# A change to a kernel

A Trainium2 kernel in raw Bass. Each change is traced through the code before it is run; then its result is given, and at the end why.

## The inputs

From the reference program:

~~~python
kernel_name = 'mk_seq_postln_d1_jaxref_r4_f0de2a'
~~~

The reference program's inputs, by name, type and shape:

~~~text
L0_attn_x: float32 [4, 1024, 256]
L0_attn_time_decay: float32 [256]
L0_attn_time_mix_k: float32 [256]
L0_attn_time_mix_v: float32 [256]
L0_attn_time_mix_r: float32 [256]
L0_attn_time_mix_g: float32 [256]
L0_attn_W_r: float32 [256, 256]
L0_attn_W_k: float32 [256, 256]
L0_attn_W_v: float32 [256, 256]
L0_attn_W_g: float32 [256, 256]
L0_attn_W_o: float32 [256, 256]
L0_attn_ln_gamma: float32 [256]
L0_attn_ln_beta: float32 [256]
L0_ffn_w_gate: float32 [704, 256]
L0_ffn_w_up: float32 [704, 256]
L0_ffn_w_down: float32 [256, 704]
~~~

## The kernel

This version passes the check below. Parts that the changes do not touch are left out, as marked.

~~~python
from contextlib import ExitStack
import concourse.bass as bass
from concourse import mybir
F32 = mybir.dt.float32
F32R = mybir.dt.float32r
I32 = mybir.dt.int32
ALU = mybir.AluOpType
ACT = mybir.ActivationFunctionType
AX = mybir.AxisListType
P = 128
B, T, C = 4, 1024, 256
HEADS, D = 16, 16
HID = 704
BLK = 16
KC = C // P
TPB = T // P
MID = P // 2 - 1
NH = (HID + P - 1) // P
HPAD = NH * P
HH = HID // 2
QUADS = HEADS // 4
EPS = 1e-5
TWO_UP = 0x40800000
ROUND_UP = 0x0B400000
ROUND = 1.5 * 2.0 ** 22
BELOW = 1.0 - 2.0 ** -23
R, V, G, K = range(4)
XR = 8
SAFE_DECAY = 1.0
SCAN = 6
FFN = 1
LAG_MAX = 7 + FFN
TAB, LN, LN2, QN = 11, 8, 4, 7
class Tile:
    def __init__(self, b, c, back=0):
        self.b, self.c, self.back = b, c, back
    def count(self, per_tile, more):
        value = self.affine(per_tile * TPB, per_tile * self.c + more)
        return min(value, per_tile * B * TPB) if isinstance(value, int) else value
    def first(self):
        return isinstance(self.b, int) and self.b == 0 and self.c == 0
    def affine(self, per_batch, more):
        return self.b * per_batch + (more + per_batch * self.back)
def wait(eng, sem, value):
    if isinstance(value, int) and value <= 0:
        return
    eng.wait_ge(sem, value)
def tile_at(b, c):
    def tile(lag):
        if isinstance(b, int):
            g = b * TPB + c - lag
            return Tile(g // TPB, g % TPB) if 0 <= g < B * TPB else None
        return Tile(b, (c - lag) % TPB, (c - lag) // TPB)
    return tile
def run_tiles(eng, step, looped, ahead=0, early=None):
    def whole(tile, c=None):
        step(tile)
        if early and c is not None:
            early(c)
# ... lines 60 to 71 left out
def turn_at(stage, general):
    return 0 if general else (2, 3, 4)[stage]
def either_path(eng, flag, run):
    too_fast = eng.value_load(flag[0:1, 0:1], min_val=0, max_val=1)
    with eng.If(too_fast == 0):
        run(False)
    with eng.If(too_fast == 1):
        run(True)
def build(nc, x, time_decay, mix_k, mix_v, mix_r, mix_g, w_r, w_k, w_v, w_g, w_o, gamma, beta,
          w_gate, w_up, w_down, out):
    with ExitStack() as ctx:
        def sb(name, shape, dt=F32):
            return ctx.enter_context(nc.sbuf_tensor(name, shape, dt))[:]
        def sem(name):
            return ctx.enter_context(nc.semaphore(name))
        bank = [ctx.enter_context(nc.psum_tensor(f"bank{i}", [P, 512], F32))[:] for i in range(8)]
        B_T, B_PA, B_PB, B_S0, B_S1, B_O, B_GATE, B_UP = bank
        w_bank = (B_GATE, B_UP)
        s_bank = (B_PA, B_PB, B_S0, B_S1)
        ident = sb("ident", [P, P])
        block = sb("block", [P, P])
# ... lines 93 to 112 left out
        half_decay = sb("half_decay", [P, KC, 2 * D])
        gamma_b = sb("gamma_b", [P, C])
        beta_b = sb("beta_b", [P, C])
        proj_t = sb("proj_t", [P, 5, KC, C])
        late = sb("late", [P, 4 * HID + HH])
        gu_in = late[:, 0:2 * NH * C].rearrange("p (i j c) -> p i j c", i=2, j=NH)
# ... lines 119 to 147 left out
        state = sb("state", [P, 2, KC, 2 * D])
        attn = sb("attn", [P, 2, KC, P])
        u1 = sb("u1", [P, C])
        u = sb("u", [P, C])
        x1 = sb("x1", [P, TPB, C])
# ... lines 153 to 157 left out
        stats = sb("stats", [P, 3, 6])
        mv = sb("mv", [P, 3, 2])
        veps = sb("veps", [P, 3])
        rstd = sb("rstd", [P, 3])
# ... lines 162 to 190 left out
        x_tr, r_v_done, g_k_done, v_tr, s_done = (sem("x_tr"), sem("r_v_done"), sem("g_k_done"),
                                                 sem("v_tr"), sem("s_done"))
        o_done, u_done, wo_done, xq_tr, gu_done = (sem("o_done"), sem("u_done"), sem("wo_done"),
                                                  sem("xq_tr"), sem("gu_done"))
        h_tr, down_done = sem("h_tr"), sem("down_done")
# ... lines 196 to 200 left out
        x_mean, y_mean = sem("x_mean"), sem("y_mean")
        s_moved, sig_ready, xq_t_ready, h_t_ready = (sem("s_moved"), sem("sig_ready"),
                                                    sem("xq_t_ready"), sem("h_t_ready"))
        s_masked, gate_pow_ready, rstd_ready, rstd2_ready = (
            sem("s_masked"), sem("gate_pow_ready"), sem("rstd_ready"), sem("rstd2_ready"))
        xb_ready, state_ready, xq_ready, hq_ready = (sem("xb_ready"), sem("state_ready"),
                                                    sem("xq_ready"), sem("hq_ready"))
        shifted, mixed, kd_ready, attn_ready, s_added, s_half_ready = (
            sem("shifted"), sem("mixed"), sem("kd_ready"), sem("attn_ready"), sem("s_added"),
            sem("s_half_ready"))
        ln_step, xquant_step, hid_step, hquant_step, ln2_step = (
            sem("ln_step"), sem("xquant_step"), sem("hid_step"), sem("hquant_step"), sem("ln2_step"))
        y_ready, xq_copied = sem("y_ready"), sem("xq_copied")
        gu_hi_ready, gu_lo_ready = sem("gu_hi_ready"), sem("gu_lo_ready")
# ... lines 215 to 218 left out
        def heads(ap):
            return bass.AP(tensor=ap.tensor, offset=ap.offset,
                           ap=[list(ap.ap[0]), [4 * D, HEADS // 2], [3 * D, 2], [1, D]])
        def kd_pair(slot, pair):
            a = kd[:, slot, 64 * pair:64 * pair + 64]
            return bass.AP(tensor=a.tensor, offset=a.offset,
                           ap=[list(a.ap[0]), [3 * D, 2], [1, D]])
        def blocks(ap, n):
            return ap.rearrange("p (a k) -> p a k", a=n)
        def per_block(ap, n):
            return ap[:, 0:n].unsqueeze(2).broadcast_to([ap.shape[0], n, BLK])
# ... lines 230 to 237 left out
        def _(sp):
# ... lines 239 to 242 left out
            sp.dma_start(td, time_decay.rearrange("(k p) -> p k", p=P),
                         allow_slow_non_contiguous=True).then_inc(small_in, 16)
            sp.dma_start(gamma_b, gamma.partition_broadcast(P)).then_inc(small_in, 16)
            sp.dma_start(beta_b, beta.partition_broadcast(P)).then_inc(small_in, 16)
            for c in range(2):
# ... lines 248 to 257 left out
            def step(tile):
                t = tile(-2)
                if t is not None:
                    wait(sp, xb_ready, t.count(1, 1 - XR))
                    sp.dma_start(x_tok[:, t.c, :], x_rows[t.count(1, 0)]).then_inc(x_in[t.c], 16)
                t = tile(7 + FFN)
                if t is not None:
                    wait(sp, y_ready, t.count(1, 1))
                    sp.dma_start(out_rows[t.count(1, 0)], y_out[:, t.c % 2, :]
                                 ).then_inc(y_stored[t.c % 2], 16)
# ... lines 268 to 271 left out
        def _(pool):
# ... lines 273 to 290 left out
            def rstd_of(t, i, general):
                wait(pool, ln_step if i < 2 else ln2_step, t.count(LN if i < 2 else LN2,
                                                                  (3, 8, 4)[i]))
                if i:
# ... lines 295 to 297 left out
                if i:
                    ready = x_norm_ready if i == 1 else rstd2_ready
                    wait(pool, (rstd_ready, x_rstd, y_rstd)[i], t.count(1, 1))
                    if general:
                        g.tensor_tensor(nmr[:, i:i + 1], mv[:, i, 0:1], rstd[:, i:i + 1], ALU.mult
                                        ).then_inc((rstd_ready, x_mean, y_mean)[i], 1)
                        wait(pool, (rstd_ready, x_mean, y_mean)[i], t.count(1, 1))
                        g.tensor_tensor(nmr[:, i:i + 1], nmr[:, i:i + 1], minus, ALU.mult
                                        ).then_inc(ready, 1)
                    else:
                        g.tensor_scalar(nmr[:, i:i + 1], mv[:, i, 0:1], rstd[:, i:i + 1], -1.0,
                                        ALU.mult, ALU.mult).then_inc(ready, 1)
            def mask(t, q):
                wait(pool, s_moved, t.count(QUADS, q + 1))
                a = scores[:, t.c % 2, 4 * q:4 * q + 4, :]
                g.affine_select(out=a, in_=a, compare_op=ALU.is_ge, fill=0.0, base=0,
                                pattern=[[0, 4], [1, P]], channel_multiplier=-1
                                ).then_inc(s_masked, 1)
            def scale_x(t, general):
                if t is not None:
                    wait(pool, xquant_step, t.count(QN, QN))
                    wait(pool, xq_tr, t.count(1, 1 - (2 if general else TPB)))
                    nb = C // BLK
                    g.tensor_tensor(blocks(xq[:, t.c], nb), blocks(x_grid, nb),
                                    per_block(x_scale, nb), ALU.mult).then_inc(xq_ready, 1)
            def step(tile, general):
# ... lines 324 to 343 left out
                if t is not None:
                    wait(pool, x_in[t.c], t.affine(16, 16))
                    wait(pool, ln_step, t.count(LN, 5 - 2 * LN))
                    g.tensor_tensor(xb[:, t.c % 2], x_tok[:, t.c], beta_b, ALU.add
                                    ).then_inc(xb_ready, 1)
# ... lines 349 to 368 left out
            def dequantize(n):
                w = pieces[n]
                rows, cols = w.shape
                a = q_grid[0:rows, n % 2, 0:cols]
                pool.wait_ge(q_step[n % 2], QN * (n // 2 + 1))
                nb = cols // BLK
                g.tensor_tensor(blocks(w, nb), blocks(a, nb),
                                per_block(q_scale[0:rows, n % 4], nb), ALU.mult).then_inc(q_ready, 1)
            def pad_hidden():
                pool.wait_ge(q_ready, len(pieces))
                g.memset(hq[:, :, HID:HPAD], 0.0).then_inc(zeroed, 1)
                pool.wait_ge(zeroed, 3)
            def early(c):
                if c == 0:
                    for n in range(len(pieces)):
                        dequantize(n)
                    pad_hidden()
# ... lines 386 to 388 left out
            def run(general):
                if general:
                    g.memset(half_pow, 0.5).then_inc(pow_reset, 1)
                run_tiles(pool, lambda tile: step(tile, general), general,
                          early=early if general else None)
# ... lines 394 to 396 left out
        def _(act):
# ... lines 398 to 404 left out
            def move_x(t):
                wait(act, x_tr, t.count(1, 1))
                wait(act, mixed, t.count(4, -4))
                s.copy(x_t[:, t.c % 2, :, 1:P + 1],
                       B_T[:, 0:C].rearrange("p (k n) -> p k n", k=KC)).then_inc(x_moved, 1)
                wait(act, x_moved, t.count(1, 1))
                prev = x_t[:, t.c % 2, :, 2:3] if t.c == 0 else x_t[:, (t.c + 1) % 2, :, P:P + 1]
                s.copy(x_t[:, t.c % 2, :, 0:1], prev).then_inc(x_t_ready, 1)
# ... lines 413 to 416 left out
            for p in range(4):
                rows = slice(32 * p, 32 * p + 32)
                s.copy(half_decay[rows], B_S0[rows, 0:C].rearrange("p (k n) -> p k n", k=KC)[:, :, rows]
                       ).then_inc(tabs_moved, 1)
            act.wait_ge(zeroed, 2)
            for i in range(5):
                act.wait_ge(w_tr, i + 1)
                s.copy(proj_t[:, i].rearrange("p k c -> p (k c)"), w_bank[i % 2]).then_inc(w_moved, 1)
            def move_gate_up(m):
                n = 5 + 4 * m
                wait(act, gu_lo_ready, KC * m)
                for k in range(KC):
                    for lo, hi in ((0, 512), (512, HID)):
                        act.wait_ge(w_tr, n + 1)
                        cols = slice(m * HID + lo, m * HID + hi)
                        s.copy(gu_hi[:, k, cols], w_bank[n % 2][:, 0:hi - lo]).then_inc(gu_hi_ready, 1)
                        s.copy(gu_full[:, k, lo:hi], w_bank[n % 2][:, 0:hi - lo]
                               ).then_inc(w_moved, 1)
                        n += 1
            def move_down():
                for j in range(NH):
                    act.wait_ge(w_tr, 13 + j + 1)
                    rows = min(P, HID - j * P)
                    s.copy(down_t[0:rows, j], w_bank[(13 + j) % 2][0:rows, 0:C]).then_inc(w_moved, 1)
            def early(c, general):
                for m in range(2):
                    if c == turn_at(m, general):
                        move_gate_up(m)
                if c == turn_at(2, general):
                    move_down()
            def score(t, q):
                wait(act, s_done, t.count(QUADS, q + 1))
                wait(act, o_done, t.count(1, -1))
                src = s_bank[q].rearrange("p (h n) -> p h n", h=4)
                s.copy(scores[:, t.c % 2, 4 * q:4 * q + 4, :], src).then_inc(s_moved, 1)
            def gate(t, i):
                wait(act, gu_done, t.count(2, i + 1))
                wait(act, hid_step, t.count(2, i - 1))
                s.activation(sig_h[:, i], B_GATE[:, 0:HH], ACT.Silu).then_inc(sig_ready, 1)
            def normalised(dst, src, i, sem):
                s.activation(dst, src, ACT.Identity, bias=nmr[:, i:i + 1], scale=rstd[:, i:i + 1]
                             ).then_inc(sem, 1)
            def step(tile, general):
                o_used, u_used = (attn_ready, attn_ready) if general else (o_done, u_done)
                ffn, x_slots = (0, 4) if general else (FFN, TPB)
                t = tile(0)
# ... lines 463 to 471 left out
                if t is not None:
# ... lines 473 to 475 left out
                    if not general:
                        wait(act, s_done, t.count(QUADS, -QUADS))
                        for par in range(2):
                            s.activation(r_par[:, t.c % 2, :, par],
# ... lines 480 to 514 left out
                if t is not None:
                    wait(act, x_norm_ready, t.count(1, 1))
                    wait(act, ln_step, t.count(LN, LN))
                    wait(act, ln2_step, t.count(LN2, 1 - x_slots * LN2))
                    wait(act, xquant_step, t.count(QN, 4 - x_slots * QN))
# ... lines 520 to 528 left out
        def _(pe):
            t_ = nc.tensor
            def transpose_x(t, general):
                wait(pe, x_in[t.c], t.affine(16, 16))
                wait(pe, x_moved, t.count(1, 0))
                wait(pe, v_tok_ready, t.count(1, -1))
                wait(pe, xq_t_ready, t.count(1, -5 - (0 if general else FFN)))
                for k in range(KC):
                    mm = t_.transpose(B_T[:, k * P:(k + 1) * P],
                                      x_tok[:, t.c, k * P:(k + 1) * P], ident)
                mm.then_inc(x_tr, 1)
            pe.wait_ge(const_step, 6)
            transpose_x(Tile(0, 0), False)
            pe.wait_ge(exceeds_ready, 1)
            t_.matmul(B_PB[0:1, 0:KC], ones[:, 0:1], exceeds, start=True, stop=True
                      ).then_inc(exceeds_sum, 1)
            pe.wait_ge(tab_step, 8)
            for k in range(KC):
                mm = t_.transpose(B_O[:, k * P:(k + 1) * P], ipow_t[:, k], ident)
            mm.then_inc(ipow_tr, 1)
            pe.wait_ge(tab_step, TAB)
            for k in range(KC):
                mm = t_.matmul(B_S0[:, k * P:(k + 1) * P], block, diag[:, k],
                               start=True, stop=True)
            mm.then_inc(block_mm, 1)
            pe.wait_ge(w_loaded, 16 * 5)
            def room(n):
                wait(pe, w_moved, n - 1)
            for n in range(5):
                room(n)
                for k in range(KC):
                    for m in range(KC):
                        mm = t_.transpose(w_bank[n % 2][:, k * C + m * P:k * C + (m + 1) * P],
                                          w_in[:, n, m, k * P:(k + 1) * P], ident)
                mm.then_inc(w_tr, 1)
            def turn_gate_up(m):
                pe.wait_ge(q_ready, 3 * (m + 1))
                n = 5 + 4 * m
                for k in range(KC):
                    for lo, hi in ((0, 4), (4, NH)):
                        room(n)
                        for j in range(lo, hi):
                            rows = min(P, HID - j * P)
                            mm = t_.transpose(w_bank[n % 2][:, (j - lo) * P:(j - lo) * P + rows],
                                              gu_in[0:rows, m, j, k * P:(k + 1) * P],
                                              ident[0:rows, 0:rows])
                        mm.then_inc(w_tr, 1)
                        n += 1
            def turn_down():
                pe.wait_ge(q_ready, len(pieces))
                for j in range(NH):
                    n = 13 + j
                    room(n)
                    rows = min(P, HID - j * P)
                    for m in range(KC):
                        mm = t_.transpose(w_bank[n % 2][0:rows, m * P:(m + 1) * P],
                                          down_in[:, m, j * P:j * P + rows], ident)
                    mm.then_inc(w_tr, 1)
            def early(c, general):
                for stage, turn in enumerate((lambda: turn_gate_up(0), lambda: turn_gate_up(1),
                                              turn_down)):
                    if c == turn_at(stage, general):
                        if c >= 4:
                            pe.wait_ge(ln_step, LN * (c - 4) + 4)
                        turn()
                        pe.wait_ge(w_moved, (9, 13, 13 + NH)[stage])
                        if stage == 2:
                            pe.wait_ge(gu_lo_ready, 4)
            pe.wait_ge(w_moved, 5)
            pe.wait_ge(tabs_moved, 5)
            def scores_of(t):
                wait(pe, rv_ready, t.count(1, 2))
                wait(pe, r_par_ready, t.count(2, 4))
                wait(pe, tanh_ready, t.count(1, 2))
                wait(pe, kd_ready, t.count(1, 2))
                wait(pe, ln2_step, t.count(LN2, 1 - (5 + FFN) * LN2))
                wait(pe, h_t_ready, t.count(2, -8 - 2 * FFN))
                wait(pe, s_moved, t.count(QUADS, 0))
                for hf in range(KC):
                    for q in range(QUADS):
                        rows = slice(32 * q, 32 * q + 32)
                        mm = t_.matmul(s_bank[q][:, hf * 256:hf * 256 + 256],
                                       rv[rows, t.c % 4, 1, hf],
                                       r_par[rows, t.c % 2, hf].rearrange("p r n -> p (r n)"),
                                       start=True, stop=True, skip_group_check=True)
                        if hf == KC - 1:
                            mm.then_inc(s_done, 1)
            def sums_of(t):
                wait(pe, kd_ready, t.count(1, 1))
                wait(pe, v_tok_ready, t.count(1, 1))
                wait(pe, attn_ready, t.count(1, 0))
                wait(pe, s_added, t.affine(TPB - 1, t.c))
                for hf in range(KC):
                    for p in range(4):
                        rows = slice(32 * p, 32 * p + 32)
                        mm = t_.matmul(B_O[rows, 256 + 32 * hf:256 + 32 * hf + 32],
                                       v_tok[:, t.c % 4, hf * P + 32 * p:hf * P + 32 * p + 32],
                                       kd_pair(t.c % 4, 4 * hf + p),
                                       start=True, stop=True, skip_group_check=True)
                mm.then_inc(u_done, 1)
                if t.c:
                    wait(pe, state_ready, t.affine(TPB - 1, t.c))
                    for hf in range(KC):
                        for p in range(4):
                            rows = slice(32 * p, 32 * p + 32)
                            t_.matmul(B_O[rows, hf * P:(hf + 1) * P], state[rows, t.c % 2, hf],
                                      rv[rows, t.c % 4, 0, hf], start=(hf == 0), stop=False,
                                      skip_group_check=True)
            def outs_of(t):
                wait(pe, s_masked, t.count(QUADS, QUADS))
                for i in range(4):
                    hf, par = i // 2, i % 2
                    for q in range(QUADS):
                        row = 32 * q
                        h = 8 * hf + 2 * q + par
                        mm = t_.matmul(B_O[row:row + 32, hf * P:(hf + 1) * P],
                                       kd[:, t.c % 4, 32 * h:32 * h + 32], scores[:, t.c % 2, 4 * q + i],
                                       start=(t.c == 0 and i == 0), stop=(par == 1),
                                       skip_group_check=True)
                mm.then_inc(o_done, 1)
            def gate_up(t, i, ffn):
                if i == 0:
                    wait(pe, xq_t_ready, t.count(1, 1))
                    wait(pe, ln_step, t.count(LN, LN * (1 + ffn) + 4))
                wait(pe, sig_ready, t.count(2, i))
                wait(pe, hid_step, t.count(2, i))
                for b, o in ((B_GATE, 0), (B_UP, HID)):
                    parts = [(x, w, k) for x, w in ((xq_hi, gu_hi), (xq_hi, gu_lo), (xq_lo, gu_hi))
                             for k in range(KC)]
                    for n, (x, w, k) in enumerate(parts):
                        mm = t_.matmul(b[:, 0:HH], x[:, t.c % 2, k], w[:, k, o + i * HH:o + (i + 1) * HH],
                                       start=(n == 0), stop=(n == len(parts) - 1))
                mm.then_inc(gu_done, 1)
            def project_g(t):
                for m in range(KC):
                    for k in range(KC):
                        t_.matmul(B_PB[:, m * P:(m + 1) * P], proj_t[:, G, k, m * P:(m + 1) * P],
                                  mix[:, t.c % 2, G, k], start=(k == 0), stop=(k == KC - 1))
            def project_r_v(t, general):
                ffn = 0 if general else FFN
                wait(pe, mixed, t.count(4, 4))
                if not general:
                    wait(pe, h_t_ready, t.count(2, -10 - 2 * ffn))
                    wait(pe, s_moved, t.count(QUADS, 2 - 2 * QUADS))
                    wait(pe, tanh_ready, t.count(1, 0))
                    wait(pe, kd_ready, t.count(1, 0))
                    project_g(t)
                wait(pe, ln2_step, t.count(LN2, 1 - (6 + ffn) * LN2))
                wait(pe, h_t_ready, t.count(2, -10 - 2 * ffn))
                wait(pe, rv_ready, t.count(1, 0))
                if not general:
                    wait(pe, r_par_ready, t.count(2, 0))
                    wait(pe, s_moved, t.count(QUADS, 2 - 2 * QUADS))
                wait(pe, tanh_ready, t.count(1, 0))
                wait(pe, kd_ready, t.count(1, 0))
                for i in (R, V):
                    for m in range(KC):
                        for k in range(KC):
                            o = (i * KC + m) * P
                            mm = t_.matmul(B_PA[:, o:o + P], proj_t[:, i, k, m * P:(m + 1) * P],
                                           mix[:, t.c % 2, i, k], start=(k == 0), stop=(k == KC - 1))
                mm.then_inc(r_v_done, 1)
            def project_g_k(t, general):
                if general:
                    project_g(t)
                    for m in range(KC):
                        for k in range(KC):
                            mm = t_.matmul(B_PB[:, C + m * P:C + (m + 1) * P],
                                           proj_t[:, K, k, m * P:(m + 1) * P],
                                           mix[:, t.c % 2, K, k], start=(k == 0), stop=(k == KC - 1))
                else:
                    for k in range(KC):
                        mm = t_.matmul(B_PB[:, C:2 * C], mix[:, t.c % 2, K, k], proj_t[:, K, k],
                                       start=(k == 0), stop=(k == KC - 1))
                mm.then_inc(g_k_done, 1)
            def spread_heads(t):
                for hf in range(KC):
                    with pe.Fori(0, D) as j:
                        wait(pe, rv_ready, t.count(1, 1))
                        pe.wait_ge(scan_step, t.count(SCAN * KC * D, SCAN * D * hf) + SCAN * j + 2)
                        for b, i in ((B_S0, 1), (B_S1, 0)):
                            mm = t_.matmul(b[:, 0:P], select, rv[:, t.c % 4, i, hf], start=True, stop=True)
                        mm.then_inc(spread, 1)
            def step(tile, general):
                ffn = 0 if general else FFN
                t = tile(4)
                if t is not None and general:
                    spread_heads(t)
                t = tile(0)
                if t is not None and not t.first():
                    transpose_x(t, general)
                t = tile(4)
                if t is not None:
                    wait(pe, attn_ready, t.count(1, 1))
                    wait(pe, sig_ready, t.count(2, -2 - 2 * ffn))
                    wait(pe, ln_step, t.count(LN, 4 - LN))
                    for k in range(KC):
                        mm = t_.matmul(B_GATE[:, 0:C], attn[:, t.c % 2, k], proj_t[:, 4, k],
                                       start=(k == 0), stop=(k == KC - 1))
                    mm.then_inc(wo_done, 1)
                t = tile(5 + ffn)
                if t is not None:
                    wait(pe, xq_ready, t.count(1, 1))
                    wait(pe, v_tok_ready, t.count(1, 4 + ffn))
                    wait(pe, xq_t_ready, t.count(1, 0))
                    wait(pe, x_moved, t.count(1, 6 + ffn))
                    for k in range(KC):
                        mm = t_.transpose(B_T[:, k * P:(k + 1) * P],
                                          xq[:, t.c, k * P:(k + 1) * P], ident)
                    mm.then_inc(xq_tr, 1)
                t = tile(1)
                if t is not None:
                    project_r_v(t, general)
                    project_g_k(t, general)
                t = None if general else tile(3)
                if t is not None:
                    sums_of(t)
                    outs_of(t)
                t = None if general else tile(2)
                if t is not None:
                    scores_of(t)
                t = tile(5 + ffn)
                if t is not None:
                    gate_up(t, 0, ffn)
                t = tile(6 + ffn)
                if t is not None:
                    wait(pe, hq_ready, t.count(1, 1))
                    wait(pe, rv_ready, t.count(1, 6 + ffn))
                    if not general:
                        wait(pe, r_par_ready, t.count(2, 12 + 2 * ffn))
                        wait(pe, s_moved, t.count(QUADS, (4 + ffn) * QUADS + 2))
                    wait(pe, tanh_ready, t.count(1, 6 + ffn))
                    wait(pe, kd_ready, t.count(1, 6 + ffn))
                    wait(pe, ln2_step, t.count(LN2, 1 - LN2))
                    for j in range(NH):
                        b = B_PA if j < 4 else B_PB
                        mm = t_.transpose(b[:, (j % 4) * P:(j % 4 + 1) * P],
                                          hq[:, t.c % 2, j * P:(j + 1) * P], ident)
                    mm.then_inc(h_tr, 1)
                t = tile(1)
                if t is not None:
                    wait(pe, rv_ready, t.count(1, 1))
                    wait(pe, x_moved, t.count(1, 2))
                    wait(pe, xq_t_ready, t.count(1, -3 - ffn))
                    wait(pe, v_tok_ready, t.count(1, 0))
                    for k in range(KC):
                        mm = t_.transpose(B_T[:, k * P:(k + 1) * P], rv[:, t.c % 4, 1, k], ident)
                    mm.then_inc(v_tr, 1)
                t = tile(5 + ffn)
                if t is not None:
                    gate_up(t, 1, ffn)
                t = tile(6 + ffn)
                if t is not None:
                    for j in range(NH):
                        if j in (0, 4):
                            wait(pe, h_t_ready, t.count(2, 1 + j // 4))
                        mm = t_.matmul(B_PA[:, 0:C], hq_t[:, t.c % 2, j], down_t[:, j],
                                       start=(j == 0), stop=(j == NH - 1))
                    mm.then_inc(down_done, 1)
            pe.wait_ge(flag_ready, 2)
            either_path(pe, flag, lambda general: run_tiles(
                pe, lambda tile: step(tile, general), general,
                early=lambda c: early(c, general)))
        @blk.vector
        def _(dve):
            v = nc.vector
            def settle_dve(n):
                v.memset(idle[0:1, 4 + n:5 + n], 0.0)
            def chained(ins, sem, value):
                ins.then_inc(sem, 1)
                wait(dve, sem, value)
            def grid(k, src, dst, nb, scale, inv, mag, sem, at):
                rows = src.shape[0]
                s3, d3, m = blocks(src, nb), blocks(dst, nb), mag[0:rows, 0:nb * BLK]
                sc, iv = scale[0:rows, 0:nb], inv[0:rows, 0:nb]
                if k:
                    wait(dve, sem, at(k))
                if k == 0:
                    ins = v.tensor_reduce(sc, s3, AX.X, ALU.max, apply_absolute_value=True)
                elif k == 1:
                    ins = v.tensor_scalar(sc, sc, 1.0 / 6.0, 1e-12, ALU.mult, ALU.max)
                elif k == 2:
                    ins = v.reciprocal(iv, sc)
                elif k == 3:
                    ins = v.scalar_tensor_tensor(d3, s3, -BELOW, per_block(inv[0:rows], nb),
                                                 ALU.mult, ALU.mult)
                elif k == 4:
                    ins = v.tensor_scalar(m.bitcast(I32), dst.bitcast(I32), TWO_UP, ROUND_UP,
                                          ALU.bitwise_and, ALU.bitwise_or)
                elif k == 5:
                    ins = v.scalar_tensor_tensor(dst, m, ROUND, dst, ALU.max, ALU.add)
                else:
                    ins = v.scalar_tensor_tensor(dst, m, ROUND, dst, ALU.max, ALU.subtract)
                ins.then_inc(sem, 1)
            dve.wait_ge(edecay_done, 1)
            v.tensor_scalar(exceeds, edecay, SAFE_DECAY, None, ALU.is_gt).then_inc(exceeds_ready, 1)
            v.tensor_scalar(edecay_min, edecay, SAFE_DECAY, None, ALU.min).then_inc(exceeds_ready, 1)
            dve.wait_ge(exceeds_sum, 1)
            v.tensor_reduce(idle[0:1, 0:1], B_PB[0:1, 0:KC], AX.X, ALU.max).then_inc(flag_ready, 1)
            dve.wait_ge(flag_ready, 1)
            v.tensor_scalar(flag[0:1], idle[0:1, 0:1], 1.0, None, ALU.min).then_inc(flag_ready, 1)
            dve.wait_ge(const_step, 6)
            first = block.rearrange("p (a b i) -> p b a i", b=2, i=D)[:, :, :, 0]
            v.tensor_reduce(parity, first, AX.X, ALU.add).then_inc(tab_step, 1)
            v.memset(zeros, 0.0).then_inc(tab_step, 1)
            dve.wait_ge(tab_step, 2)
            dve.wait_ge(decay_done, 2)
            n = 2
            for k in range(KC):
                v.tensor_tensor_scan(pow_up[:, k], tab_decay[:, k:k + 1].broadcast_to([P, P // 2]),
# ... lines 839 to 852 left out
            def quantize(n, k):
                w = pieces[n]
                rows, cols = w.shape
                if k == 0:
                    wait(dve, q_ready, n - 3)
                    if n in (0, 3):
                        dve.wait_ge(*((gate_loaded, 16 * 2), (ffn_loaded, 16 * 3))[n // 3])
                if k == 3:
                    wait(dve, q_ready, n - 1)
                grid(k, w, q_grid[0:rows, n % 2, 0:cols], cols // BLK, q_scale[:, n % 4],
                     q_inv[:, n % 4], q_mag[:, n % 2], q_step[n % 2], lambda i: QN * (n // 2) + i)
            def low_parts(m):
                dve.wait_ge(w_moved, 9 + 4 * m)
                for k in range(KC):
                    cols = slice(m * HID, (m + 1) * HID)
                    v.tensor_tensor(gu_lo[:, k, cols], gu_full[:, k],
                                    gu_hi[:, k, cols].bitcast(F32), ALU.subtract
                                    ).then_inc(gu_lo_ready, 1)
            def weights(n):
                for k in range(QN):
                    quantize(n, k)
                    quantize(n + 1, k)
            def early(c, general):
# ... lines 876 to 882 left out
                if c == 0 and general:
                    for n in range(0, len(pieces), 2):
                        weights(n)
                    for m in range(2):
                        low_parts(m)
            def norm(k, src, n, sem, t, first):
                if k:
                    wait(dve, sem, t.count(LN if n < 2 else LN2, first + k - 1))
                if k == 0:
                    v.bn_stats(stats[:, n], src).then_inc(sem, 1)
                elif k == 1:
                    settle_dve(n)
                    v.bn_aggr(mv[:, n], stats[:, n]).then_inc(sem, 1)
                else:
                    v.tensor_scalar(veps[:, n:n + 1], mv[:, n, 1:2], EPS, None, ALU.add
                                    ).then_inc(sem, 1)
            def scan_heads(t):
# ... lines 900 to 902 left out
                for hf in range(KC):
                    done = t.count(SCAN * KC * D, SCAN * D * hf)
                    wait(dve, attn_ready, t.count(1, 0))
                    v.memset(scan_sum[:, hf], 0.0).then_inc(scan_reset, 1)
                    with dve.Fori(0, D) as j:
                        wait(dve, scan_reset, t.count(KC, hf + 1))
                        wait(dve, carry_reset, t.affine(1, 1))
                        wait(dve, kd_ready, t.count(1, 1))
                        carry = scan_carry[:, bass.ds(j + hf * D, 1)]
                        dve.wait_ge(scan_step, done + SCAN * j + 1)
                        v.tensor_scalar(select, block, select_row[:, bass.ds(j, 1)], None, ALU.mult
                                        ).then_inc(scan_step, 1)
                        dve.wait_ge(spread, t.count(KC * D, hf * D) + j + 1)
                        v.tensor_tensor(scan_kv, kd[:, t.c % 4, hf * P:(hf + 1) * P], B_S0[:, 0:P],
                                        ALU.mult).then_inc(scan_step, 1)
                        dve.wait_ge(scan_step, done + SCAN * j + 3)
                        settle_dve(3)
                        v.tensor_tensor_scan(scan_state, decay[:, hf:hf + 1].broadcast_to([P, P]),
                                             scan_kv, carry, ALU.mult, ALU.add
                                             ).then_inc(scan_step, 1)
                        dve.wait_ge(scan_step, done + SCAN * j + 4)
                        v.tensor_tensor(scan_out, scan_state, B_S1[:, 0:P], ALU.mult
                                        ).then_inc(scan_step, 1)
                        v.tensor_copy(carry, scan_state[:, P - 1:P]).then_inc(scan_step, 1)
                        dve.wait_ge(scan_step, done + SCAN * j + 6)
                        v.tensor_tensor(scan_sum[:, hf], scan_sum[:, hf], scan_out, ALU.add
                                        ).then_inc(scan_step, 1)
            def step(tile, general):
                ffn = 0 if general else FFN
                t0, t1, t3, t4 = (tile(lag) for lag in (0, 1, 3, 4))
                t5, t6, t7 = (tile(lag + ffn) for lag in (5, 6, 7))
                tx = t4 if general else tile(5)
                def mix_of(i):
                    if t0 is None:
                        return
                    if i == 0:
                        wait(dve, shifted, t0.count(1, 1))
                        wait(dve, r_v_done, t0.count(1, -1))
                        wait(dve, g_k_done, t0.count(1, -1))
                    for k in range(KC):
                        ins = v.scalar_tensor_tensor(
                            mix[:, t0.c % 2, i, k], shift[:, t0.c % 2, k], mu[:, i, k:k + 1],
                            x_t[:, t0.c % 2, k, 1:P + 1], ALU.mult, ALU.add)
                    ins.then_inc(mixed, 1)
                def xgrid(k):
                    if tx is None:
                        return
                    if k == 0:
                        wait(dve, x1_ready, tx.count(1, 1))
                        wait(dve, xq_ready, tx.count(1, 0))
                    grid(k, x1[:, tx.c], x_grid, C // BLK, x_scale, x_inv, x_mag, xquant_step,
                         lambda i: tx.count(QN, i))
                def hgrid(k):
                    if t6 is None:
                        return
                    if k == 0:
                        wait(dve, hid_step, t6.count(2, 2))
                        wait(dve, hq_ready, t6.count(1, 0))
                    grid(k, hid, h_grid, HID // BLK, h_scale, h_inv, h_mag, hquant_step,
                         lambda i: t6.count(QN, i))
                def norm1(k):
                    if t4 is not None:
                        if k == 0:
                            wait(dve, wo_done, t4.count(1, 1))
                        norm(k, B_GATE[:, 0:C], 0, ln_step, t4, 1)
                def norm2(k):
                    if t4 is not None:
                        if k == 0:
                            wait(dve, ln_step, t4.count(LN, 5))
                        norm(k, u, 1, ln_step, t4, 6)
                def norm3(k):
                    if t7 is not None:
                        if k == 0:
                            wait(dve, ln2_step, t7.count(LN2, 1))
                        norm(k, u2, 2, ln2_step, t7, 2)
                def gated(i):
                    if t5 is None:
                        return
                    if i == 0:
                        wait(dve, hquant_step, t5.count(QN, 0))
                    wait(dve, sig_ready, t5.count(2, i + 1))
                    v.tensor_tensor(hid[:, i * HH:(i + 1) * HH], sig_h[:, i], B_UP[:, 0:HH], ALU.mult
                                    ).then_inc(hid_step, 1)
                if t4 is not None and general:
                    scan_heads(t4)
                    dve.wait_ge(scan_step, t4.count(SCAN * KC * D, SCAN * KC * D) + 1)
                    wait(dve, gate_pow_ready, t4.count(1, 1))
                    wait(dve, wo_done, t4.count(1, -1))
                    v.tensor_tensor(attn[:, t4.c % 2], scan_sum, gate_pow[:, t4.c % 4], ALU.mult
                                    ).then_inc(attn_ready, 1)
                def xstep(k):
                    if not general:
                        xgrid(k)
                def gate_power():
                    if t1 is None:
                        return
                    wait(dve, attn_ready, t1.count(1, -3))
                    wait(dve, tanh_ready, t1.count(1, 1))
                    if general:
                        wait(dve, pow_reset, 1)
                    v.scalar_tensor_tensor(gate_pow[:, t1.c % 4], sig_g[:, t1.c % 2], 1.0, half_pow,
                                           ALU.add, ALU.mult).then_inc(gate_pow_ready, 1)
                hgrid(0)
                hgrid(1)
                if t7 is not None:
                    wait(dve, down_done, t7.count(1, 1))
                    wait(dve, y_ready, t7.count(1, 0))
                    v.tensor_tensor(u2, B_PA[:, 0:C], x1[:, t7.c], ALU.add).then_inc(ln2_step, 1)
                hgrid(2)
                norm3(0)
                norm1(0)
                hgrid(3)
                xstep(0)
                norm1(1)
                norm3(1)
                norm1(2)
                norm3(2)
                if t5 is not None:
                    wait(dve, xq_copied, t5.count(1, 1))
                    wait(dve, gu_done, t5.count(2, -2))
                    v.tensor_tensor(xq_lo[:, t5.c % 2],
                                    B_T[:, 0:C].rearrange("p (k n) -> p k n", k=KC),
                                    xq_hi[:, t5.c % 2].bitcast(F32), ALU.subtract
                                    ).then_inc(xq_t_ready, 1)
                if t4 is not None:
                    v.scalar_tensor_tensor(u1, B_GATE[:, 0:C], mv[:, 0, 0:1], gamma_b,
                                           ALU.subtract, ALU.mult).then_inc(ln_step, 1)
                hgrid(4)
                xstep(1)
                if t4 is not None:
                    wait(dve, ln_step, t4.count(LN, 4))
                    wait(dve, rstd_ready, t4.count(1, 1))
                    wait(dve, xb_ready, t4.count(1, 1))
                    wait(dve, x1_ready, t4.count(1, 0))
                    v.scalar_tensor_tensor(u, u1, rstd[:, 0:1], xb[:, t4.c % 2], ALU.mult, ALU.add
                                           ).then_inc(ln_step, 1)
                if t1 is not None:
                    wait(dve, g_k_done, t1.count(1, 1))
                    wait(dve, tanh_ready, t1.count(1, 1))
                    wait(dve, attn_ready if general else u_done, t1.count(1, -3))
                    if general:
                        v.tensor_copy(kd[:, t1.c % 4, 0:C], B_PB[:, C:2 * C]).then_inc(kd_ready, 1)
                    else:
                        v.tensor_tensor(heads(kd[:, t1.c % 4]),
                                        B_PB[:, C:2 * C].rearrange("p (a b i) -> p a b i", b=2, i=D),
                                        ipow.rearrange("p (a b i) -> p a b i", b=2, i=D), ALU.mult
                                        ).then_inc(kd_ready, 1)
                    if general:
                        gate_power()
                if general:
                    hgrid(5)
                    norm2(0)
                    hgrid(6)
                else:
                    hgrid(5)
                    hgrid(6)
                    norm2(0)
                xstep(2)
                norm2(1)
                moves = t3 is not None and t3.c != TPB - 1 and not general
                if t3 is not None and not general:
                    wait(dve, o_done, t3.count(1, 1))
                    wait(dve, u_done, t3.count(1, 1))
                    wait(dve, gate_pow_ready, t3.count(1, 1))
                    wait(dve, wo_done, t3.count(1, -1))
                    v.tensor_tensor(attn[:, t3.c % 2], B_O[:, 0:256].rearrange("p (k n) -> p k n", k=KC),
                                    gate_pow[:, t3.c % 4], ALU.mult).then_inc(attn_ready, 1)
                norm2(2)
                if moves:
                    part = B_O[:, 256:256 + 4 * D].rearrange("p (k n) -> p k n", k=KC)
                    wait(dve, state_ready, t3.affine(TPB - 1, t3.c))
                    if t3.c == 0:
                        v.tensor_copy(s_part, part).then_inc(s_added, 1)
                    else:
                        v.tensor_tensor(s_part, part, state[:, t3.c % 2], ALU.add
                                        ).then_inc(s_added, 1)
                if not general:
                    gate_power()
                xstep(3)
                gated(0)
                xstep(4)
                mix_of(R)
                if moves:
                    wait(dve, s_added, t3.affine(TPB - 1, t3.c + 1))
                    v.tensor_tensor(s_half, s_part, half_decay, ALU.mult).then_inc(s_half_ready, 1)
# ... lines 1088 to 1103 left out
            def run(general):
                if general:
                    dve.wait_ge(w_tr, 5)
                    v.tensor_reduce(select_row, ident.rearrange("p (h j) -> p j h", j=D), AX.X,
                                    ALU.add).then_inc(select_step, 1)
                    dve.wait_ge(select_step, 1)
                    v.memset(scan_sum, 0.0).then_inc(scan_step, 1)
                run_tiles(dve, lambda tile: step(tile, general), general,
                          early=lambda c: early(c, general))
            dve.wait_ge(flag_ready, 2)
            either_path(dve, flag, run)
_INS = ["L0_attn_x", "L0_attn_time_decay", "L0_attn_time_mix_k", "L0_attn_time_mix_v",
# ... lines 1116 to 1118 left out
_OUTS = [((B, T, C), "float32")]
def kernel(**inputs):
# ... lines 1121 to 1126 left out
    for name in _INS:
        a = _np.ascontiguousarray(inputs[name])
        arrays[f"in_{name}_dram"] = a
        args.append(nc.dram_tensor(f"in_{name}_dram", a.shape, _mybir.dt.from_np(a.dtype), kind="ExternalInput").ap())
    for i, (shape, dtype) in enumerate(_OUTS):
        dt = _mybir.dt.from_np(_np.dtype(dtype))
        args.append(nc.dram_tensor(f"out_{i}_dram", shape, dt, kind="ExternalOutput").ap())
# ... lines 1134 to 1138 left out
~~~

## The check

Each version is built for the chip and then run in the instruction-level simulator with its race detector on. The run must end, and the outputs must be finite and agree with the reference within bounds. A version can fail by a data race, a semaphore race, a deadlock, NaN or inf, wrong values, a read of memory that it has not written, or a refusal by the build. The simulator fills memory that was never written with NaN and refuses most reads of bytes that still belong to an earlier tile.

## Change 1, to the kernel above

~~~diff
--- before.py
+++ after.py
@@ -588,8 +588,6 @@
                 for stage, turn in enumerate((lambda: turn_gate_up(0), lambda: turn_gate_up(1),
                                               turn_down)):
                     if c == turn_at(stage, general):
-                        if c >= 4:
-                            pe.wait_ge(ln_step, LN * (c - 4) + 4)
                         turn()
                         pe.wait_ge(w_moved, (9, 13, 13 + NH)[stage])
                         if stage == 2:
@@ -601,6 +599,7 @@
                 wait(pe, r_par_ready, t.count(2, 4))
                 wait(pe, tanh_ready, t.count(1, 2))
                 wait(pe, kd_ready, t.count(1, 2))
+                wait(pe, ln_step, t.count(LN, 4 - 2 * LN))
                 wait(pe, ln2_step, t.count(LN2, 1 - (5 + FFN) * LN2))
                 wait(pe, h_t_ready, t.count(2, -8 - 2 * FFN))
                 wait(pe, s_moved, t.count(QUADS, 0))
@@ -646,10 +645,9 @@
                                        start=(t.c == 0 and i == 0), stop=(par == 1),
                                        skip_group_check=True)
                 mm.then_inc(o_done, 1)
-            def gate_up(t, i, ffn):
+            def gate_up(t, i):
                 if i == 0:
                     wait(pe, xq_t_ready, t.count(1, 1))
-                    wait(pe, ln_step, t.count(LN, LN * (1 + ffn) + 4))
                 wait(pe, sig_ready, t.count(2, i))
                 wait(pe, hid_step, t.count(2, i))
                 for b, o in ((B_GATE, 0), (B_UP, HID)):
@@ -701,6 +699,16 @@
                         mm = t_.matmul(B_PB[:, C:2 * C], mix[:, t.c % 2, K, k], proj_t[:, K, k],
                                        start=(k == 0), stop=(k == KC - 1))
                 mm.then_inc(g_k_done, 1)
+            def project_out(t, general):
+                if t is not None:
+                    wait(pe, attn_ready, t.count(1, 1))
+                    wait(pe, ln_step, t.count(LN, 4 - LN))
+                    if not general:
+                        wait(pe, s_moved, t.count(QUADS, QUADS + 3))
+                    for k in range(KC):
+                        mm = t_.matmul(B_S0[:, 0:C], attn[:, t.c % 2, k], proj_t[:, 4, k],
+                                       start=(k == 0), stop=(k == KC - 1))
+                    mm.then_inc(wo_done, 1)
             def spread_heads(t):
                 for hf in range(KC):
                     with pe.Fori(0, D) as j:
@@ -717,15 +725,8 @@
                 t = tile(0)
                 if t is not None and not t.first():
                     transpose_x(t, general)
-                t = tile(4)
-                if t is not None:
-                    wait(pe, attn_ready, t.count(1, 1))
-                    wait(pe, sig_ready, t.count(2, -2 - 2 * ffn))
-                    wait(pe, ln_step, t.count(LN, 4 - LN))
-                    for k in range(KC):
-                        mm = t_.matmul(B_GATE[:, 0:C], attn[:, t.c % 2, k], proj_t[:, 4, k],
-                                       start=(k == 0), stop=(k == KC - 1))
-                    mm.then_inc(wo_done, 1)
+                if general:
+                    project_out(tile(4), general)
                 t = tile(5 + ffn)
                 if t is not None:
                     wait(pe, xq_ready, t.count(1, 1))
@@ -749,7 +750,7 @@
                     scores_of(t)
                 t = tile(5 + ffn)
                 if t is not None:
-                    gate_up(t, 0, ffn)
+                    gate_up(t, 0)
                 t = tile(6 + ffn)
                 if t is not None:
                     wait(pe, hq_ready, t.count(1, 1))
@@ -774,9 +775,11 @@
                     for k in range(KC):
                         mm = t_.transpose(B_T[:, k * P:(k + 1) * P], rv[:, t.c % 4, 1, k], ident)
                     mm.then_inc(v_tr, 1)
+                if not general:
+                    project_out(tile(3), general)
                 t = tile(5 + ffn)
                 if t is not None:
-                    gate_up(t, 1, ffn)
+                    gate_up(t, 1)
                 t = tile(6 + ffn)
                 if t is not None:
                     for j in range(NH):
@@ -964,7 +967,7 @@
                     if t4 is not None:
                         if k == 0:
                             wait(dve, wo_done, t4.count(1, 1))
-                        norm(k, B_GATE[:, 0:C], 0, ln_step, t4, 1)
+                        norm(k, B_S0[:, 0:C], 0, ln_step, t4, 1)
                 def norm2(k):
                     if t4 is not None:
                         if k == 0:
@@ -1025,7 +1028,7 @@
                                     xq_hi[:, t5.c % 2].bitcast(F32), ALU.subtract
                                     ).then_inc(xq_t_ready, 1)
                 if t4 is not None:
-                    v.scalar_tensor_tensor(u1, B_GATE[:, 0:C], mv[:, 0, 0:1], gamma_b,
+                    v.scalar_tensor_tensor(u1, B_S0[:, 0:C], mv[:, 0, 0:1], gamma_b,
                                            ALU.subtract, ALU.mult).then_inc(ln_step, 1)
                 hgrid(4)
                 xstep(1)
~~~

### Trace

1. Hunks in order.
- `early`: the `ln_step` wait for `c >= 4` goes; banks B_GATE/B_UP (`w_bank`).
- `scores_of`: gains `wait(pe, ln_step, t.count(LN, 4 - 2 * LN))`; banks B_PA, B_PB, B_S0, B_S1.
- `gate_up`: loses its `ffn` argument and its `ln_step` wait; banks B_GATE, B_UP.
- New `project_out`: matmul into `B_S0[:, 0:C]`, reads `attn` and `proj_t`, waits `attn_ready`, `ln_step`, `s_moved`, increments `wo_done`.
- PE `step`: the old block at tile(4) on B_GATE goes with its `sig_ready` wait; the general path calls `project_out(tile(4))` there, the other path calls `project_out(tile(3))` after `v_tr`. Both `gate_up` calls follow the new signature.
- DVE `norm1` and the `u1` instruction read B_S0 instead of B_GATE.

2. Operands. `B_S0[:, 0:C]` is 128 x 256 fp32, 1 KiB of one 2 KiB bank. The group is two matmuls, start at k=0 and stop at k=1. VectorE takes one PSUM input in `bn_stats`, and one in the `u1` instruction beside SBUF `mv` and `gamma_b`. All legal, as on B_GATE.

3. Does `project_out` overwrite scores that ScalarE has yet to copy? `s_bank` is (B_PA, B_PB, B_S0, B_S1), so B_S0 is q=2. In step s the fast path runs `scores_of(tile(2))` before `project_out(tile(3))`. For g3 = 0 at s=3, g2 = 1: the wait is 4*0+7 = 7, the four copies of tile 0 plus three of tile 1. For g3 = 10 it is 47 = 4*11+3. For g3 = 31 it is 131, cut to 128 by `count`, and all 32 tiles have been copied by then. `score(t, q)` waits `s_done` to q+1 and `mask` pairs q with count q+1, so the third increment belongs to q=2. B_S1 may still be being read, but that is another bank. The calling order of `score` is in left-out lines; the counts fit only q in order.

4. Do the next scores overwrite the projection before VectorE has read it? The projection of tile g made in step g+3 is read in step g+4 by `norm1(0)` and then `u1`. In that step `scores_of` handles g2 = g+2 and waits 8*(g+2)+4-16 = 8g+4. The `ln_step` increments per tile are stats 1, aggregate 2, `veps` 3, `u1` 4, so 8g+4 means `u1` of tile g completed. For g2 = 2 that is 4; for g2 = 0 and 1 it is negative and nothing has been projected. For g2 = 31 it is 8*29+4. The next `project_out` (g+1) waits 8*(g+1)+4-8 = 8g+4 as well, which covers step 34, where no scores run.
The Trainium skill's PSUM page forbids two engines in the same bank and quadrant at once, even at disjoint columns; these waits cover the whole bank, so scores columns 256-511 are guarded too.

5. Accumulation bits. The same page says a first matmul clears bits over the whole bank in the quadrants it writes. Could that break an open group? Each score matmul is a single start/stop group, its data already copied; the projection group has no other B_S0 matmul between k=0 and k=1. No group is cut.

6. Can the new `scores_of` wait deadlock? It needs `u1` of tile(4) in step s. VectorE issues `u1` before `kd` of tile(1), and `scores_of` already waits `kd_ready` to g2+2, which is exactly tile(1)'s `kd`. So the new wait asks for something earlier in the VectorE queue than an existing wait. At the tail (s=33, tile(1) absent), VectorE reaches `u1` of tile 29 after `xq_copied` of tile(6), whose transpose PE issued before the scores. No new dependence on PE's later work is printed.

7. Can `project_out(tile(3))` wait for something behind it? `attn_ready` to g3+1: VectorE makes `attn` of t3 after `o_done`, `u_done`, `gate_pow_ready` and `wo_done` to g3-1. PE issued `outs_of(t3)` earlier in this step, `wo_done` g3-1 is at least one step old, and `gate_pow` for g3 is two steps old. VectorE's `gated(0)`, which needs the gate of this step, is issued after `attn`. So no circle on VectorE.

8. What of `s_moved` before `gate_up(t, 1)`? A circle would arise if ScalarE ran `gate(t, 1)` before the q=2 copy, since gate 1 needs the second `gu_done` that now lies behind `project_out`. The h transposes of tile(7) already wait `4*(g7+5)+2`, the first two copies of tile(2), before `gate_up(1)`. The third copy's place is in ScalarE's partly left-out `step`, so this order is not settled by print. Copies 0 and 1 are known to precede gate 1; copy 2 needs only `s_done` and `o_done`, both earlier on PE. This remains the one open risk.

9. B_GATE after the removals. Its remaining writers are `w_bank` transposes and `gate_up`; its readers are ScalarE copies and `gate`. `gate_up(t, i)` waits `sig_ready` 2g+i, so the previous Silu has read it, and B_UP is guarded by `hid_step`. The removed `ln_step` wait protected the `u1` read of B_GATE, which no longer exists; the same holds in `early`, where c=4 was the only case. `room(n)` and `w_moved` cover the weight turns, and on the fast path `gate_up` starts only at step 6. The removed `sig_ready` wait was 2*g4-4 = 2*g6, the value `gate_up(0)` itself takes.

10. `attn` slots. Two slots by t.c % 2; writing g waits `wo_done` g-1, so the projection of g-2 has finished. `norm1` waits `wo_done` g4+1, raised by the last matmul, with one increment per tile as before. No new incrementer appears on any semaphore.

11. The general path. `spread_heads(tile(4))` writes `B_S0[:, 0:P]` before `project_out(tile(4))`. The VectorE `attn` instruction waits for the whole tile's `scan_step`, so `scan_kv` reads have completed when `attn_ready` arrives. In the next step `spread_heads` waits `scan_step` +2, whose `select` instruction VectorE issues after having waited `ln_step` 4 for `u`; thus `u1` has completed before the new write. In this path `s_moved` is rightly not waited, since no scores run there.

12. Setup. B_S0 held the `half_decay` product; `pe.wait_ge(tabs_moved, 5)` closes its reads before any step.

13. Weighing: the riskiest new access is the projection written into B_S0 between two score tiles. Its front is closed by `s_moved` at `QUADS + 3`, and its back by `ln_step` at `4 - 2 * LN`. No race, stale read or wrong value follows from the print. A hang over ScalarE's unseen order of copy 2 and gate 1 is possible but not indicated. The forecast is a pass.

Verdict before the run: it passes the check (chance of passing: 83 in 100).

### Result

The version passed the check. It also gave the right result on a Trainium2 chip.

## Why change 1 passed

A near version failed with a data race:

~~~text
PsumBankConflict: PSUM bank conflict (core 0): PE WRITE(bank3) and the earlier DVE READ(bank3) both use PSUM bank 3, partitions 0-31, and nothing orders them: the earlier instruction is DVE instruction #1386 and engine PE is only synchronized with DVE instructions through #1383.
Prior Instruction I-14235 : DVE BNStats wait:S[wo_done]>=30 out=[dt.float32@stats_set:[[18, 128], [1, 6]]] in=[dt.float32@bank3_set:[[512, 128], [1, 256]]]  update:S[ln_step]++1
[cut]
~~~

From that version to this one:

~~~diff
--- before.py
+++ after.py
@@ -600,5 +600,5 @@
                 wait(pe, tanh_ready, t.count(1, 2))
                 wait(pe, kd_ready, t.count(1, 2))
-                wait(pe, ln_step, t.count(LN, 4 - 3 * LN))
+                wait(pe, ln_step, t.count(LN, 4 - 2 * LN))
                 wait(pe, ln2_step, t.count(LN2, 1 - (5 + FFN) * LN2))
                 wait(pe, h_t_ready, t.count(2, -8 - 2 * FFN))
~~~

The easiest place to break is the last score tile, where `scores_of` overwrites `B_S0` after `project_out` put its result there. For tile 2 to 30, `wait(pe, kd_ready, t.count(1, 2))` asks for the `kd` that VectorE issues after `u1` of two tiles earlier, behind its `ln_step` wait. For tile 31, `count` cuts 33 to 32, already reached a step before, so that cover is gone. There `wait(pe, ln_step, t.count(LN, 4 - 2 * LN))` must hold: 8*31 - 12 = 236 = 8*29 + 4, the completed `u1` of tile 29, after its `bn_stats`.

The near version's `4 - 3 * LN` gives 228, only `u1` of tile 28. Its message fits: `bank3` is `B_S0`, and `BNStats` with `wo_done` at 30 is `norm1(0)` of tile 29. The message is cut before naming the PE write; likely it is `scores_of` for tile 31, because `project_out` of tile 30 waits 236 by itself. The rule, from the message and the Trainium skill's PSUM page, is that two engines may not touch one bank and quadrant unordered.

The trace in hindsight. The forecast was right. Step 4 decided it: 8g+4 for scores of tile g+2, with 8*29+4 = 236 for tile 31, is exactly what the near version lacks. Step 6 noticed that `kd_ready` already asks for something later, and that tile(1) is absent at the tail, but used this only against deadlock; it did not say that the new wait decides solely for tile 31. Step 8 rested on ScalarE's left-out order of the third copy and the second gate; the passing run settles that doubt for the path it took. Step 3 rested partly on the unseen `score` calls, and step 11 on the partly left-out `scan_heads`. The near version differs only inside `scores_of`, which only the fast path calls, so the inputs took that path and the run does not test step 11.

To carry over. When a PSUM result moves into a bank that another group rewrites, check the rewriting group's wait at the last tiles, where a capped count such as `kd_ready` no longer implies that the reader has finished.
